# A change to a kernel

A Trainium2 kernel in raw Bass. Each change is traced through the code before it is run; then its result is given, and at the end why.

## The inputs

From the reference program:

~~~python
kernel_name = 'mk_gps_d1_gnn_r16_8e442d'
~~~

The reference program's inputs, by name, type and shape:

~~~text
x: float32 [3125, 256]
src: int32 [50000]
dst: int32 [50000]
edge_type_3: int32 [50000]
L0_gnn_conv_w: float32 [3, 3, 256, 256]
L0_gnn_gru_wih: float32 [3, 768, 256]
L0_gnn_gru_whh: float32 [3, 768, 256]
L0_gnn_gru_bih: float32 [3, 768]
L0_gnn_gru_bhh: float32 [3, 768]
L0_gnn_ln_gamma: float32 [256]
L0_gnn_ln_beta: float32 [256]
L0_mix_Wqkv: float32 [768, 256]
L0_mix_bqkv: float32 [768]
L0_mix_Wproj: float32 [256, 256]
L0_mix_bproj: float32 [256]
L0_mix_temperature: float32 [1, 8, 1, 1]
L0_ffn_Wg: float32 [256, 8]
L0_ffn_bg: float32 [8]
L0_ffn_W1: float32 [8, 256, 1024]
L0_ffn_b1: float32 [8, 1024]
L0_ffn_W2: float32 [8, 1024, 256]
L0_ffn_b2: float32 [8, 256]
~~~

## The kernel

This version passes the check below. Parts that the changes do not touch are left out, as marked.

~~~python
import concourse.bass as bass
from concourse import mybir
from contextlib import ExitStack
F32 = mybir.dt.float32
F16 = mybir.dt.float16
BF16 = mybir.dt.bfloat16
I16 = mybir.dt.int16
I32 = mybir.dt.int32
ALU = mybir.AluOpType
ACT = mybir.ActivationFunctionType
AX = mybir.AxisListType
N, C, E = 3125, 256, 50000
STEPS, TYPES = 3, 3
P = 128
KC = C // P
PT = 112
TILES = 28
NP = PT * TILES
GW = 4 * PT
GROUPS = NP // GW
LAST = N - PT * (TILES - 1)
# ... lines 22 to 39 left out
HEADS, HD = 8, 32
ND = HD // 2 + 1
FEAT = ND * HD + HD + 1
FCH = (FEAT + P - 1) // P
FP = FCH * P
VD = HD + 1
SC = float(HD) ** 0.25
# ... lines 47 to 50 left out
def counted(eng, sem, base):
    count = [0]
    def step(ins):
        count[0] += 1
        ins.then_inc(sem, 1)
        eng.wait_ge(sem, base + count[0])
        return count[0]
    return step
def scoped(nc, ctx):
    mine = []
    def sem(name):
        mine.append(nc.alloc_semaphore(name))
        return mine[-1]
# ... lines 64 to 68 left out
def gps_layer_kernel(nc, A):
    def sb(name, shape, dt=F32):
        return nc.alloc_sbuf_tensor(name, shape, dt)
    sem = nc.alloc_semaphore
# ... lines 73 to 77 left out
    sums = nc.dram_tensor("h_sums", [NP, C], F32).ap()
# ... lines 79 to 82 left out
    ident = sb("ident", [P, P])
    ones = sb("ones", [1, 512])
# ... lines 85 to 94 left out
    with nc.Block() as block:
        @block.gpsimd
        def _(e):
            e.memset(ident[:, :], 0.0).then_inc(s_z, 1)
            e.wait_ge(s_z, 1)
            e.affine_select(out=ident[:, :], in_=ident[:, :], compare_op=ALU.not_equal, fill=1.0,
                            base=0, pattern=[[-1, P]], channel_multiplier=1).then_inc(s_c, 1)
            e.memset(ones[:, :], 1.0).then_inc(s_c, 1)
            e.iota(iota_d[:, :], [[1, DT]], base=0, channel_multiplier=0).then_inc(s_c, 1)
        @block.vector
        def _(e):
            e.wait_ge(s_c, 3)
            for t in range(TYPES):
                e.tensor_scalar(iota_keys[:, t * DT:(t + 1) * DT], iota_d[:, :], TYPEKEY * t, None, ALU.add).then_inc(cdve, 1)
            e.wait_ge(cdve, 3)
    edge_tables(nc, A, ones, keys, bases, idx0, idx1, tab)
    with nc.sbuf_tensor("acc_mix", [PT, TILES, C], F32) as acc:
        with nc.sbuf_tensor("xnT", [P, KC, NP], F32) as xnT:
# ... lines 113 to 116 left out
    with nc.sbuf_tensor("acc", [PT, TILES, C], F32) as acc:
        gnn_out(nc, A, acc, acc_rows, sums)
        ffn(nc, A, acc, ident, ones, slots_in, slots_out, out)
def edge_tables(nc, A, ones, keys, bases, idx0, idx1, tab):
    with ExitStack() as ctx:
        sem = scoped(nc, ctx)
        def sb(name, shape, dt=F32):
            return ctx.enter_context(nc.sbuf_tensor(name, shape, dt))
        def ps(name, shape):
            return ctx.enter_context(nc.psum_tensor(name, shape, F32))
# ... lines 127 to 133 left out
        low, high, span = (sb(f"e_{n}", [1, NB]) for n in ("low", "high", "span"))
# ... lines 135 to 143 left out
        with nc.Block() as block:
# ... lines 145 to 155 left out
            def _(e):
                e.memset(anti[:, :], 0.0).then_inc(e_io, 1)
                e.wait_ge(e_io, 1)
                e.affine_select(out=anti[:, :], in_=anti[:, :], compare_op=ALU.not_equal, fill=1.0,
                                base=1 - P, pattern=[[1, P]], channel_multiplier=1).then_inc(e_io, 1)
# ... lines 161 to 223 left out
def normalise(nc, tag, acc, xnT, ident, load=None, rows=None, cols=None, keep=None):
    with ExitStack() as ctx:
        sem = scoped(nc, ctx)
# ... lines 227 to 231 left out
        xr = ctx.enter_context(nc.sbuf_tensor(f"{tag}_xr", [PT, 2, C], F32))
        pt = [ctx.enter_context(nc.psum_tensor(f"{tag}_pt{i}", [P, KC, 256], F32)) for i in range(2)]
        n_z, n_in, n_d, n_v, n_s, n_x, n_t, n_c, n_o, n_g, n_l, n_b = (sem(f"norm_{tag}_{n}") for n in (
            "zeroed", "loaded", "dve", "var", "std", "rows", "turned", "copied", "stored", "high", "low", "stats"))
        with nc.Block() as block:
            @block.vector
            def _(e):
# ... lines 239 to 241 left out
                with e.Fori(0, TILES) as i:
                    e.bn_stats(stats[:, bass.ds(i, 1), :].rearrange("p a c -> p (a c)"), acc[:, bass.ds(i, 1), :].rearrange("p a c -> p (a c)")).then_inc(n_b, 1)
# ... lines 244 to 249 left out
                e.sem_inc(n_v, 1)
                e.wait_ge(n_s, 1)
                step(e.reciprocal(rstd[:, :], std[:, :]))
                with e.Fori(0, TILES // 2) as pair:
                    i = pair * 2
                    for b in range(2):
# ... lines 256 to 258 left out
                        e.tensor_scalar(xr[:, b, :], acc[:, bass.ds(i + b, 1), :].rearrange("p a c -> p (a c)"),
                                        mv[:, bass.ds(i + b, 1), 0], rstd[:, bass.ds(i + b, 1)],
                                        ALU.subtract, ALU.mult).then_inc(n_x, 1)
                        if rows is not None:
                            e.wait_ge(n_g, i + b + 1)
                            e.tensor_tensor(gm[:, bass.ds(i + b, 1), C:2 * C].rearrange("p a c -> p (a c)"), xr[:, b, :],
                                            gm[:, bass.ds(i + b, 1), 0:C].rearrange("p a c -> p (a c)"), ALU.subtract).then_inc(n_l, 1)
            @block.scalar
            def _(e):
                e.wait_ge(n_v, 1)
                e.activation(std[:, :], rstd[:, :], ACT.Sqrt).then_inc(n_s, 1)
                if keep is not None:
                    e.sem_inc(n_g, 2)
                with e.Fori(0, TILES // 2) as pair:
                    i = pair * 2
                    for b in range(2):
                        e.wait_ge(n_x, i + b + 1)
                        if rows is not None:
                            e.activation(gm[:, bass.ds(i + b, 1), 0:C].rearrange("p a c -> p (a c)"), xr[:, b, :], ACT.Copy).then_inc(n_g, 1)
                        if keep is not None:
                            e.activation(keep[:, bass.ds(i + b, 1), :].rearrange("p a c -> p (a c)"), xr[:, b, :], ACT.Copy).then_inc(n_g, 1)
                        e.wait_ge(n_t, i + b + 3)
                        e.activation(xnT[:, :, bass.ds((i + b) * PT, PT)], pt[b][:, :, 0:PT], ACT.Copy).then_inc(n_c, 1)
            @block.tensor
            def _(e):
                e.sem_inc(n_c, 2)
                e.sem_inc(n_t, 2)
                with e.Fori(0, TILES // 2) as pair:
                    i = pair * 2
                    for b in range(2):
                        e.wait_ge(n_x, i + b + 1)
                        e.wait_ge(n_c, i + b + 1)
                        for k in range(KC):
                            last = e.transpose(pt[b][:, k, 0:PT], xr[:, b, k * P:(k + 1) * P], ident[0:PT, 0:PT])
                        last.then_inc(n_t, 1)
            @block.sync
            def _(e):
                if load is not None:
                    n = PT * (TILES - 1)
                    e.dma_start(acc[:, 0:TILES - 1, :], load[0:n, :].rearrange("(i p) c -> p i c", p=PT)).then_inc(n_in, 16)
                    e.wait_ge(n_z, 1)
                    e.dma_start(acc[0:LAST, TILES - 1, :], load[n:N, :]).then_inc(n_in, 16)
                    e.wait_ge(n_l, TILES)
                    e.dma_start(rows.rearrange("(i p) c -> p i c", p=PT), gm[:, :, :]).then_inc(n_o, 16)
                    e.wait_ge(n_c, TILES + 2)
                    e.dma_start(cols, xnT[:, :, :]).then_inc(n_o, 16)
                    e.wait_ge(n_o, 32)
def mix(nc, A, acc, xnT, ident, ones):
    with ExitStack() as ctx:
        m_parts = ctx.enter_context(nc.sbuf_tensor("moments", [P, HEADS * FCH, 3, VD], BF16))
        qT = [ctx.enter_context(nc.sbuf_tensor(f"q_cols{i}", [P, KC, NP], F16)) for i in range(2)]
        mix_moments(nc, A, xnT, ident, ones, m_parts, qT)
        yo = ctx.enter_context(nc.sbuf_tensor("mix_y", [PT, TILES, C], F32))
        mix_queries(nc, ident, m_parts, qT, yo)
        mix_project(nc, A, acc, ident, ones, yo)
def mix_moments(nc, A, xnT, ident, ones, m_parts, qT):
    with ExitStack() as ctx:
        sem = scoped(nc, ctx)
        def sb(name, shape, dt=F32):
# ... lines 318 to 509 stand in the diff
                step(e.tensor_tensor(M[:, :, :], M[:, :, :], m_parts[:, :, 0, :], ALU.subtract))
                step(e.tensor_copy(m_parts[:, :, 1, :], M[:, :, :]))
                step(e.tensor_tensor(m_parts[:, :, 2, :], M[:, :, :], m_parts[:, :, 1, :], ALU.subtract))
def mix_queries(nc, ident, m_parts, qT, yo):
    with ExitStack() as ctx:
        sem = scoped(nc, ctx)
        def sb(name, shape, dt=F32):
            return ctx.enter_context(nc.sbuf_tensor(f"mq_{name}", shape, dt))
        def ps(name, shape):
            return ctx.enter_context(nc.psum_tensor(f"mq_{name}", shape, F32))
        HPC = P // HD
        wrap = sb("wrap", [P, HPC, HD + HD // 2])
        sel = sb("sel", [P, HPC, FP], F16)
        rep = sb("rep", [P, HPC, P], F16)
        ones_row = sb("ones_row", [1, GW], F16)
        one_rows = sb("one_rows", [1, P], F16)
        a = [sb(f"a{b}", [P, GW]) for b in range(2)]
        F = [sb(f"F{c}", [P, GW]) for c in range(FCH)]
        zero = sb("zero", [1, P], F16)
        zero_y = sb("zero_y", [1, 4 * 3 * VD], F16)
        Fh = [[sb(f"Fh{b}{c}", [P, GW], F16) for c in range(FCH)] for b in range(2)]
        Fl = [[sb(f"Fl{b}{c}", [P, GW], F16) for c in range(FCH)] for b in range(2)]
        yr = sb("yr", [PT, 4, 1])
        ysum = sb("ysum", [PT, 4, VD])
        pa = ps("pa", [P, GW])
        pb = [ps(f"pb{c}", [P, GW]) for c in range(FCH)]
        py = [ps(f"py{b}", [PT, 4, 3, VD]) for b in range(2)]
        S = {n: sem(f"mq_{n}") for n in ("set", "ready", "a", "a_out", "b", "feat", "f_hi", "f_lo", "f_lo_pool", "y", "recip", "y_out")}
        TURNS = GROUPS * HEADS
        ON_POOL = (0, 1, 3)
        ON_DVE = [c for c in range(FCH) if c not in ON_POOL]
        def rows(c):
            return 2 * HD if c == FCH - 1 else P
        def turns(body, lead):
            def run(e):
                if lead:
                    lead(e, 0, 0)
                with e.Fori(0, TURNS // 2 - 1) as p:
                    for b in range(2):
                        body(e, p * 2 + b, b, True)
                body(e, TURNS - 2, 0, True)
                body(e, TURNS - 1, 1, False)
            return run
        with nc.Block() as block:
            @block.vector
            def _(e):
                step = counted(e, S["set"], 0)
                for hh in range(HPC):
                    step(e.tensor_copy(wrap[:, hh, 0:HD], ident[:, hh * HD:(hh + 1) * HD]))
                    step(e.tensor_copy(wrap[:, hh, HD:HD + HD // 2], ident[:, hh * HD:hh * HD + HD // 2]))
                step(e.memset(sel[:, :, :], 0.0))
                w4 = wrap[:, :, :].ap
                win = bass.AP(wrap[:, :, :].tensor, wrap[:, :, :].offset, [list(w4[0]), [HD + HD // 2, HPC], [1, ND], [1, HD]])
# ... lines 563 to 574 left out
                e.sem_inc(S["ready"], 1)
                e.sem_inc(S["f_lo"], len(ON_DVE))
                e.sem_inc(S["feat"], FCH + 1)
                e.sem_inc(S["y_out"], 2)
                def low(e, w, b, c):
                    e.wait_ge(S["f_hi"], w * FCH + c + 1 + FCH)
                    e.wait_ge(S["y"], w + 1)
                    e.tensor_tensor(Fl[b][c][0:rows(c), :], F[c][0:rows(c), :], Fh[b][c][0:rows(c), :], ALU.subtract).then_inc(S["f_lo"], 1)
                def features(e, w, b):
                    e.wait_ge(S["a_out"], w + 2)
                    for c in range(FCH):
                        u = w * FCH + c
                        e.wait_ge(S["b"], u + 1)
                        e.wait_ge(S["f_hi"], u + 1)
                        if c in ON_POOL:
                            e.wait_ge(S["f_lo_pool"], w * len(ON_POOL) + ON_POOL.index(c) + 1)
                        else:
                            e.wait_ge(S["f_lo"], w * len(ON_DVE) + ON_DVE.index(c) + 1)
                        e.tensor_tensor(F[c][0:rows(c), :], a[b][0:rows(c), :], pb[c][0:rows(c), :], ALU.mult).then_inc(S["feat"], 1)
# ... lines 594 to 611 left out
            def _(e):
                e.sem_inc(S["a_out"], 1)
                e.sem_inc(S["f_hi"], FCH)
                def high(e, w, b):
# ... lines 616 to 622 left out
                def body(e, w, b, more):
                    if more:
                        high(e, w + 1, 1 - b)
                turns(body, high)(e)
            @block.gpsimd
            def _(e):
                e.sem_inc(S["f_lo_pool"], len(ON_POOL))
                def low(e, w, b):
                    for c in ON_POOL:
                        e.wait_ge(S["f_hi"], w * FCH + c + 1 + FCH)
                        e.wait_ge(S["y"], w + 1)
                        e.tensor_tensor(Fl[b][c][0:rows(c), :], F[c][0:rows(c), :], Fh[b][c][0:rows(c), :], ALU.subtract).then_inc(S["f_lo_pool"], 1)
                def body(e, w, b, more):
                    if more:
                        low(e, w + 1, 1 - b)
                turns(body, low)(e)
            @block.tensor
            def _(e):
# ... lines 641 to 645 left out
                def factor(e, w, bank, s, o, last_chunk):
                    g, h = w // HEADS, w % HEADS
                    for i in range(2):
                        mm = e.matmul(bank[:, :], s[:, bass.ds(h % HPC, 1), o:o + P].rearrange("p a c -> p (a c)"),
                                      qT[i][:, bass.ds(h // HPC, 1), bass.ds(g * GW, GW)].rearrange("p a c -> p (a c)"),
                                      start=(i == 0), stop=(i == 1 and not last_chunk))
                    if last_chunk:
                        mm = e.matmul(bank[:, :], one_rows[:, :], ones_row[:, :], start=False, stop=True)
# ... lines 654 to 657 left out
                def multiply(e, w, b, c):
# ... lines 659 to 667 left out
                    for t in range(4):
                        for f, parts in ((Fh, 3), (Fl, 2)):
                            mm = e.matmul(py[b][:, t, 0:parts, :].rearrange("p i e -> p (i e)"), f[b][c][:, t * PT:(t + 1) * PT],
# ... lines 671 to 677 left out
                def body(e, w, b, more):
                    if more:
                        vector(e, w + 1, 1 - b)
                    for c in range(FCH):
                        if more:
                            rotated(e, w + 1, 1 - b, c)
                        mm = multiply(e, w, b, c)
                    mm.then_inc(S["y"], 1)
                turns(body, lead)(e)
def mix_project(nc, A, acc, ident, ones, yo):
    with ExitStack() as ctx:
        sem = scoped(nc, ctx)
        def sb(name, shape, dt=F32):
            return ctx.enter_context(nc.sbuf_tensor(f"mp_{name}", shape, dt))
        def ps(name, shape):
            return ctx.enter_context(nc.psum_tensor(f"mp_{name}", shape, F32))
# ... lines 694 to 699 left out
        S = {n: sem(f"mp_{n}") for n in ("in", "ys", "turned", "yT", "sum", "added")}
        PAIRS = TILES // 2
        def tiles(body):
            def run(e):
                with e.Fori(0, PAIRS - 1) as p:
                    for b in range(2):
                        body(e, p * 2 + b, b, True)
                body(e, TILES - 2, 0, True)
                body(e, TILES - 1, 1, False)
            return run
        with nc.Block() as block:
            @block.sync
            def _(e):
                e.dma_start(wp[:, :, :], A["WprojT"].rearrange("(k p) n -> p k n", p=P)).then_inc(S["in"], 16)
                e.dma_start(bp[:, :], A["L0_mix_bproj"].rearrange("(a n) -> a n", a=1)).then_inc(S["in"], 16)
            @block.scalar
            def _(e):
# ... lines 717 to 719 left out
                def body(e, i, b, more):
                    if more:
                        turn(e, i + 1, 1 - b)
                    e.wait_ge(S["turned"], i + 3)
                    e.wait_ge(S["sum"], i + 1)
                    e.activation(yT[b][:, :, :], pt[b][:, :, :], ACT.Copy).then_inc(S["yT"], 1)
# ... lines 726 to 728 left out
            def _(e):
                e.sem_inc(S["turned"], 2)
                e.sem_inc(S["sum"], 2)
                e.wait_ge(S["in"], 32)
                def turn(e, i, b):
                    e.wait_ge(S["ys"], i + 1)
                    e.wait_ge(S["yT"], i + 1)
                    for k in range(KC):
                        mm = e.transpose(pt[b][:, k, :], ys[b][:, k * P:(k + 1) * P], ident[0:PT, 0:PT])
                    mm.then_inc(S["turned"], 1)
                def body(e, i, b, more):
# ... lines 740 to 749 left out
            def _(e):
                e.sem_inc(S["yT"], 2)
                e.sem_inc(S["added"], 2)
                def body(e, i, b, more):
                    e.wait_ge(S["sum"], i + 3)
                    r = acc[:, bass.ds(i, 1), :].rearrange("p a c -> p (a c)")
                    e.tensor_tensor(r, r, po[b][:, :], ALU.add).then_inc(S["added"], 1)
                tiles(body)(e)
def gnn_weights(nc, A, products, acc, acc_rows):
    with ExitStack() as ctx:
        sem = scoped(nc, ctx)
        wm = ctx.enter_context(nc.sbuf_tensor("gw_wm", [P, TYPES, STEPS, KC, C], F32))
        wi = ctx.enter_context(nc.sbuf_tensor("gw_wi", [P, TYPES, KC, 3 * C], F32))
# ... lines 763 to 810 left out
        def sb(name, shape, dt=F32):
            return ctx.enter_context(nc.sbuf_tensor(f"g_{name}", shape, dt))
# ... lines 813 to 821 left out
        B["at"] = sb("at", [1, NB], I32)
# ... lines 823 to 831 left out
        sem = scoped(nc, ctx)
        def sb(name, shape, dt=F32):
            return ctx.enter_context(nc.sbuf_tensor(f"g{s}_{name}", shape, dt))
        def ps(name, shape):
            return ctx.enter_context(nc.psum_tensor(f"g{s}_{name}", shape, F32))
        names = ("w_in", "b_in", "set", "onehot", "batch", "added", "tables", "paced", "cleared", "ended", "pr", "pz", "pi", "ph", "r", "z", "t1", "t2", "n", "d",
                 "dz", "hnew", "turn", "rows_hi", "rows_lo", "hsum", "row_store", "col_store", "base_in")
        S = {n: sem(f"g{s}_{n}") for n in names}
# ... lines 840 to 843 left out
        rT, zT, t1, nT, dT, shift, at = B["rT"], B["zT"], B["t1"], B["nT"], B["dT"], B["shift"], B["at"]
        base = sb("base", [P, KC, GW]) if last_step else None
# ... lines 846 to 1077 left out
                    e.tensor_tensor(brz[:, :, :], bi[:, :, :], bh[:, :, :], ALU.add).then_inc(S["set"], 1)
                else:
                    e.sem_inc(S["set"], 1)
# ... lines 1081 to 1109 left out
        sem = scoped(nc, ctx)
        def sb(name, shape, dt=F32):
            return ctx.enter_context(nc.sbuf_tensor(f"go_{name}", shape, dt))
        gm = sb("sums", [PT, TILES, C])
# ... lines 1114 to 1124 left out
            def _(e):
                e.dma_start(gm[:, :, :], sums.rearrange("(i p) c -> p i c", p=PT)).then_inc(o_gm, 16)
                e.dma_start(gam[:, :], A["L0_gnn_ln_gamma"].rearrange("(a c) -> a c", a=1).to_broadcast([PT, C])).then_inc(o_in, 16)
                e.dma_start(bet[:, :], A["L0_gnn_ln_beta"].rearrange("(a c) -> a c", a=1).to_broadcast([PT, C])).then_inc(o_in, 16)
                e.dma_start(acc[:, :, :], acc_rows.rearrange("(i p) c -> p i c", p=PT)).then_inc(o_acc, 16)
            @block.scalar
            def _(e):
                e.wait_ge(o_v, 1)
                e.activation(std[:, :], rstd[:, :], ACT.Sqrt).then_inc(o_s, 1)
# ... lines 1134 to 1174 left out
        sem = scoped(nc, ctx)
        def sb(name, shape, dt=F32):
            return ctx.enter_context(nc.sbuf_tensor(f"fg_{name}", shape, dt))
        wg, bg = sb("wg", [P, KC, XPT]), sb("bg", [1, XPT])
        none = sb("none", [P, C])
        xs = [sb(f"xs{b}", [P, KC, PT]) for b in range(2)]
# ... lines 1181 to 1201 left out
            def _(e):
                e.iota(io_i[:, :], [[1, XPT]], base=0, channel_multiplier=0).then_inc(f_io, 1)
# ... lines 1204 to 1249 left out
        sem = scoped(nc, ctx)
        def sb(name, shape, dt=F32):
            return ctx.enter_context(nc.sbuf_tensor(f"fr_{name}", shape, dt))
        io_i, io = sb("io_i", [PT, XPT], I32), sb("io", [PT, XPT])
        before = sb("before", [PT, PT])
        column = sb("column", [PT, 1])
# ... lines 1256 to 1258 left out
        run = sb("run", [1, TILES + 1, XPT])
        count_i, count = sb("count_i", [1, XPT], I32), sb("count", [1, XPT])
        start = sb("start", [1, XPT + 1])
        base = sb("base", [1, XPT])
        offset = sb("offset", [1, TILES, XPT])
# ... lines 1264 to 1313 left out
            def _(e):
                e.wait_ge(r_taken, 1)
                flat = taken[:, :, :].rearrange("p t x -> p (t x)")
                e.matmul(pc[:, :], column[:, :], flat, start=True, stop=True).then_inc(r_count, 1)
                e.matmul(pr[:, :], before[:, :], flat, start=True, stop=False)
                e.wait_ge(r_off, 1)
                e.matmul(pr[:, :], ones[0:1, 0:PT], offset[:, :, :].rearrange("p t x -> p (t x)"), start=False, stop=True).then_inc(r_rank, 1)
def ffn_turn(nc, ident, slots_in, slotsT):
    with ExitStack() as ctx:
        sem = scoped(nc, ctx)
# ... lines 1324 to 1328 left out
        turned, copied = sem("ft_turned"), sem("ft_copied")
# ... lines 1330 to 1332 left out
            def _(e):
                with e.Fori(0, LOADS // 2) as pair:
                    for b in range(2):
                        n = pair * 2 + b
                        e.wait_ge(turned, n * H + H)
                        e.dma_start(xr[b][:, :, :], slots_in[bass.ds(n * PART * P, PART * P), :].rearrange("(a p) c -> p a c", p=P)).then_inc(loaded[b], 16)
# ... lines 1339 to 1353 left out
            def _(e):
                with e.Fori(0, LOADS) as n:
                    for q in range(H):
                        e.wait_ge(turned, n * H + q + 1 + 2 * H)
                        e.activation(slotsT[:, :, bass.ds(n * (PART * P) + q * 2 * P, 2 * P)], pt[q % 2][:, :, :], ACT.Copy).then_inc(copied, 1)
def ffn_experts(nc, A, slotsT, first_tile, slots_out):
    with ExitStack() as ctx:
        sem = scoped(nc, ctx)
        def sb(name, shape, dt=F32):
            return ctx.enter_context(nc.sbuf_tensor(f"f_{name}", shape, dt))
# ... lines 1364 to 1373 left out
        x_b, x_p1, x_h, x_p2, x_y, x_done = (sem(f"ffn_{n}") for n in ("bias", "hidden_sum", "hidden", "expert_sum", "rows", "expert_done"))
        NFT = SLOTS // ST
        def tiles(e, x):
            t0 = e.value_load(first_tile[0:1, x:x + 1], min_val=0, max_val=NFT - 1)
            t1 = e.value_load(first_tile[0:1, x + 1:x + 2], min_val=1, max_val=NFT)
            return e.Fori(t0, t1)
# ... lines 1380 to 1444 left out
        sem = scoped(nc, ctx)
# ... lines 1446 to 1451 left out
            def _(e):
                for n in range(2 * TILES):
                    if n >= RING:
                        e.wait_ge(used, n - RING + 1)
                    e.indirect_dma_start(y[n % RING][:, :], None, slots_out, bass.IndirectOffsetOnAxis(ap=pos[:, n % 2, n // 2:n // 2 + 1], axis=0)).then_inc(landed[n % RING], 16)
# ... lines 1457 to 1492 left out
    arrays, A = {}, {}
# ... lines 1494 to 1496 left out
        A[name] = nc.dram_tensor(f"in_{name}", a.shape, _mybir.dt.from_np(a.dtype), kind="ExternalInput").ap()
# ... lines 1498 to 1501 left out
~~~

## The check

Each version is built for the chip and then run in the instruction-level simulator with its race detector on. The run must end, and the outputs must be finite and agree with the reference within bounds. A version can fail by a data race, a semaphore race, a deadlock, NaN or inf, wrong values, a read of memory that it has not written, or a refusal by the build. The simulator fills memory that was never written with NaN and refuses most reads of bytes that still belong to an earlier tile. The race detector takes semaphore waits and drains, with what follows from them, as order. Queue order serves between TensorE's matmuls and transposes, except in the row-tile case below; on another engine it does not order a compute instruction's write after an earlier compute instruction's read, whatever the distance. It also counts as data races, when nothing orders them, two engines on one PSUM bank and 32-partition quadrant, reads included; two matmuls from different row tiles of one tiling mode into one bank and quadrant; and two Pool instructions in which different Q7 cores both read or both write the same 16 partitions, the cores being counted from each operand's start partition. A wait on an engine's compute instruction covers its earlier compute instructions. Most reads of SBUF or PSUM bytes last written under another tensor's name are refused, padding included.

## Change 1, to the kernel above

~~~diff
--- before.py
+++ after.py
@@ -318,192 +318,277 @@
             return ctx.enter_context(nc.sbuf_tensor(f"mk_{name}", shape, dt))
         def ps(name, shape):
             return ctx.enter_context(nc.psum_tensor(f"mk_{name}", shape, F32))
+        NF = ND * HD + HD
+        NW = NF + 1
+        HH = HEADS // 2
         w = sb("w", [P, KC, 3 * C])
-        wb = sb("wb", [1, 3 * C])
+        bq = sb("bq", [P, KC])
+        bq2 = sb("bq2", [KC, P])
+        bkv = sb("bkv", [3, 2 * C])
+        part = [sb(f"part{i}", [3, 2 * C], BF16) for i in range(3)]
+        left = sb("left", [3, 2 * C])
+        three = sb("three", [3, 2 * C])
+        bias3 = sb("bias3", [3, 2 * C], BF16)
+        ones3 = sb("ones3", [3, PT], BF16)
+        block_sum = sb("block_sum", [P, P // HD])
+        block_ones = sb("block_ones", [P, P // HD, HD])
         temp = sb("temp", [P, HEADS])
         tsq = sb("tsq", [P, HEADS])
         factor = sb("factor", [P, HEADS, FCH])
         M = sb("M", [P, HEADS * FCH, VD])
-        mask = sb("mask", [PT, TILES])
-        xs = [sb(f"xs{b}", [P, KC, PT]) for b in range(2)]
-        sq = sb("sq", [PT, 2 * C])
-        ss = sb("ss", [PT, 3, 2 * HEADS])
-        one = sb("one", [PT, HEADS])
-        ext = sb("ext", [PT, HEADS, HD + HD // 2])
-        qn = sb("qn", [PT, C])
-        F = sb("F", [PT, HEADS, ND * HD + HD])
-        Fh, Fl = ([sb(f"F{n}{b}", [PT, HEADS, FP], F16) for b in range(2)] for n in "hl")
-        vf, vr = sb("vf", [PT, HEADS, VD]), sb("vr", [PT, HEADS, VD])
-        v = [[sb(f"v{b}{i}", [PT, HEADS, VD], BF16) for i in range(3)] for b in range(2)]
-        zero = sb("zero", [P, 15 * VD])
-        pqk = [ps(f"pqk{b}", [PT, 2 * C]) for b in range(2)]
-        pv = [ps(f"pv{b}", [PT, C]) for b in range(2)]
-        pm = [ps(f"pm{i}", [P, 15 * VD]) for i in range(3)]
-        pqt = ps("pqt", [P, KC, PT])
-        S = {n: sem(f"mk_{n}") for n in ("in", "set", "vset", "dve", "pool", "xs", "proj", "pfree", "sq", "ss", "sqrt", "qn", "qt",
-                                         "q_hi", "q_lo", "feat", "f_hi", "f_lo", "f_lo_pool", "vf", "v_parts", "mm", "out")}
-        NF = ND * HD + HD
-        H2 = HEADS // 2
-        PAIRS = TILES // 2
-        def tiles(body):
-            def run(e):
-                with e.Fori(0, PAIRS - 1) as p:
-                    for b in range(2):
-                        body(e, p * 2 + b, b, True)
-                body(e, TILES - 2, 0, True)
-                body(e, TILES - 1, 1, False)
-            return run
-        def ext_window():
-            a = ext[:, :, :].ap
-            return bass.AP(ext[:, :, :].tensor, ext[:, :, :].offset, [list(a[0]), [HD + HD // 2, HEADS], [1, ND], [1, HD]])
+        mask = sb("mask", [PT, 1])
+        one = sb("one", [PT, HEADS, 1])
+        qc = [sb(f"qc{b}", [P, GW]) for b in range(2)]
+        qs = [sb(f"qs{b}", [P, GW]) for b in range(2)]
+        qr = [sb(f"qr{b}", [P, GW]) for b in range(2)]
+        qn = [sb(f"qn{b}", [P, GW]) for b in range(2)]
+        sq = [sb(f"sq{b}", [PT, C]) for b in range(2)]
+        ss = [sb(f"ss{b}", [PT, 3, HEADS]) for b in range(2)]
+        ext = [sb(f"ext{b}", [PT, HEADS, HD + HD // 2]) for b in range(2)]
+        F = [sb(f"F{b}", [PT, HEADS, NW]) for b in range(2)]
+        vf = [sb(f"vf{b}", [PT, HEADS, VD]) for b in range(2)]
+        sums = sb("sums", [P, 5 * 512])
+        pm = [ps(f"pm{i}", [P, 512]) for i in range(5)]
+        pkv = [ps(f"pkv{b}", [PT, 2 * C]) for b in range(2)]
+        S = {n: sem(f"mk_{n}") for n in ("in", "zero", "mask", "set", "biased", "bq_sum", "bq", "q_sum", "q_out", "q_norm", "q_root", "q_dve", "q_new", "q_hi", "q_lo",
+                                         "kv", "sq", "v", "ss", "root", "small", "ext", "wrap", "linear", "feat", "mm", "sums", "turned", "out")}
+        QT = GROUPS * KC
+        def column(h, f):
+            return (h // 2) * NW + f
+        def pieces(h):
+            a, b = column(h, 0), column(h, NW)
+            cut = (a // 512 + 1) * 512
+            return ((a, cut), (cut, b))
         with nc.Block() as block:
             @block.sync
             def _(e):
                 e.dma_start(w[:, :, :], A["WqkvT"].rearrange("(k p) n -> p k n", p=P)).then_inc(S["in"], 16)
-                e.dma_start(wb[:, :], A["L0_mix_bqkv"].rearrange("(a n) -> a n", a=1)).then_inc(S["in"], 16)
+                e.dma_start(bq2[:, :], A["L0_mix_bqkv"][0:C].rearrange("(k p) -> k p", p=P)).then_inc(S["in"], 16)
+                e.dma_start(bkv[:, :], A["L0_mix_bqkv"][C:3 * C].rearrange("(a n) -> a n", a=1).to_broadcast([3, 2 * C])).then_inc(S["in"], 16)
                 e.dma_start(temp[:, :], A["L0_mix_temperature"].rearrange("a h b c -> (a b c) h").to_broadcast([P, HEADS])).then_inc(S["in"], 16)
             @block.gpsimd
             def _(e):
-                e.memset(mask[:, :], 1.0 / N).then_inc(S["set"], 1)
+                e.memset(mask[:, :], 1.0 / N).then_inc(S["zero"], 1)
+                e.wait_ge(S["zero"], 1)
+                e.affine_select(out=mask[:, :], in_=mask[:, :], compare_op=ALU.is_ge, fill=0.0, base=LAST - 1,
+                                pattern=[[0, 1]], channel_multiplier=-1).then_inc(S["mask"], 1)
+            @block.tensor
+            def _(e):
+                def project(i):
+                    if i >= 2:
+                        e.wait_ge(S["sq"], i - 1)
+                        e.wait_ge(S["v"], i - 1)
+                        e.wait_ge(S["ext"], i - 1)
+                    for k in range(KC):
+                        e.matmul(pkv[i % 2][:, :], xnT[:, k, i * PT:(i + 1) * PT], w[:, k, C:3 * C], start=(k == 0), stop=False)
+                    e.matmul(pkv[i % 2][:, :], ones3[:, :], bias3[:, :], start=False, stop=True).then_inc(S["kv"], 1)
+                def query(n):
+                    g, m = n // KC, n % KC
+                    if n >= 2:
+                        e.wait_ge(S["q_out"], 2 * (n - 1))
+                    for k in range(KC):
+                        mm = e.matmul(pm[n % 2][:, 0:GW], w[:, k, m * P:(m + 1) * P], xnT[:, k, g * GW:(g + 1) * GW], start=(k == 0), stop=(k == KC - 1))
+                    mm.then_inc(S["q_sum"], 1)
+                def norm(n):
+                    e.wait_ge(S["q_out"], 2 * (n + 1))
+                    if n >= 2:
+                        e.wait_ge(S["q_root"], n - 1)
+                    e.matmul(pm[2 + n % 2][:, 0:GW], block_ones[:, :, :].rearrange("p a b -> p (a b)"), qs[n % 2][:, :], start=True, stop=True).then_inc(S["q_norm"], 1)
+                e.wait_ge(S["in"], 16 * 4)
+                e.matmul(pm[4][:, 0:KC], bq2[:, :], ident[0:KC, 0:KC], start=True, stop=True).then_inc(S["bq_sum"], 1)
                 e.wait_ge(S["set"], 1)
-                m = mask[:, TILES - 1:TILES]
-                e.affine_select(out=m, in_=m, compare_op=ALU.is_ge, fill=0.0, base=LAST - 1,
-                                pattern=[[0, 1]], channel_multiplier=-1).then_inc(S["set"], 1)
-                e.sem_inc(S["v_parts"], 1)
-                e.wait_ge(S["vset"], 1)
-                none = zero[0:PT, 0:HEADS * VD].rearrange("p (h e) -> p h e", h=HEADS)
-                e.sem_inc(S["f_lo_pool"], 1)
-                def body(e, i, b, more):
-                    n = 3 * i
-                    e.wait_ge(S["vf"], i + 1)
-                    e.wait_ge(S["mm"], i + 1)
-                    e.tensor_tensor(v[b][0][:, :, :], vf[:, :, :], none, ALU.subtract).then_inc(S["pool"], 1)
-                    e.wait_ge(S["pool"], n + 1)
-                    e.tensor_tensor(vr[:, :, :], vf[:, :, :], v[b][0][:, :, :], ALU.subtract).then_inc(S["pool"], 1)
-                    e.wait_ge(S["pool"], n + 2)
-                    e.tensor_tensor(v[b][1][:, :, :], vr[:, :, :], none, ALU.subtract).then_inc(S["pool"], 1)
-                    e.wait_ge(S["pool"], n + 3)
-                    e.tensor_tensor(v[b][2][:, :, :], vr[:, :, :], v[b][1][:, :, :], ALU.subtract).then_inc(S["v_parts"], 1)
-                    e.wait_ge(S["f_hi"], 2 * i + 2)
-                    e.tensor_tensor(Fl[b][:, H2:HEADS, 0:NF], F[:, H2:HEADS, :], Fh[b][:, H2:HEADS, 0:NF], ALU.subtract).then_inc(S["f_lo_pool"], 1)
-                tiles(body)(e)
+                for n in range(QT):
+                    query(n)
+                    if n:
+                        norm(n - 1)
+                norm(QT - 1)
+                e.wait_ge(S["biased"], 1)
+                project(0)
+                project(1)
+                e.wait_ge(S["q_root"], QT)
+                for i in range(TILES):
+                    e.wait_ge(S["v"], i + 1)
+                    e.wait_ge(S["linear"], i + 1)
+                    e.wait_ge(S["feat"], i + 1)
+                    for h in range(0, HEADS, 2):
+                        for half in range(2):
+                            for d in range(2):
+                                a, b = pieces(h + d)[half]
+                                f = a - column(h + d, 0)
+                                mm = e.matmul(pm[a // 512][64 * d:64 * d + VD, a % 512:a % 512 + b - a], vf[i % 2][:, h + d, :], F[i % 2][:, h + d, f:f + b - a],
+                                              start=(i == 0 and a % 512 == 0), stop=(i == TILES - 1), skip_group_check=True)
+                    mm.then_inc(S["mm"], 1)
+                    if i + 2 < TILES:
+                        project(i + 2)
+                e.wait_ge(S["sums"], 10)
+                for m in range(3):
+                    for j in range(min(15, HEADS * FCH - 15 * m)):
+                        h, c = (15 * m + j) // FCH, (15 * m + j) % FCH
+                        r = 64 * (h % 2)
+                        o = column(h, c * P)
+                        mm = e.matmul(pm[m][:, j * VD:(j + 1) * VD], sums[r:r + VD, o:o + P], ident[r:r + VD, r:r + VD], start=(j == 0), stop=True, skip_group_check=True)
+                    mm.then_inc(S["turned"], 1)
             @block.scalar
             def _(e):
-                def load_x(e, i, b):
-                    e.wait_ge(S["proj"], i + 1)
-                    e.activation(xs[b][:, :, :], xnT[:, :, bass.ds(i * PT, PT)], ACT.Copy).then_inc(S["xs"], 1)
-                def body(e, i, b, more):
-                    e.wait_ge(S["proj"], i + 3)
-                    e.activation(sq[:, :], pqk[b][:, :], ACT.Square).then_inc(S["sq"], 1)
+                def query(n):
+                    m = n % KC
+                    e.wait_ge(S["q_sum"], n + 1)
+                    if n >= 2:
+                        e.wait_ge(S["q_norm"], n - 1)
+                        e.wait_ge(S["q_new"], n - 1)
+                    e.activation(qs[n % 2][:, :], pm[n % 2][:, 0:GW], ACT.Square, bias=bq[:, m:m + 1]).then_inc(S["q_out"], 1)
+                    e.activation(qc[n % 2][:, :], pm[n % 2][:, 0:GW], ACT.Identity, bias=bq[:, m:m + 1]).then_inc(S["q_out"], 1)
+                def root(n):
+                    e.wait_ge(S["q_norm"], n + 1)
+                    if n >= 2:
+                        e.wait_ge(S["q_new"], n - 1)
+                    e.activation(qr[n % 2][:, :], pm[2 + n % 2][:, 0:GW], ACT.Sqrt, scale=1.0 / (16 * SC * SC)).then_inc(S["q_root"], 1)
+                def high(n):
+                    g, m = n // KC, n % KC
+                    e.wait_ge(S["q_new"], n + 1)
+                    e.activation(qT[0][:, m, g * GW:(g + 1) * GW], qn[n % 2][:, :], ACT.Copy).then_inc(S["q_hi"], 1)
+                def spread(i):
+                    e.wait_ge(S["kv"], i + 1)
+                    if i >= 2:
+                        e.wait_ge(S["ss"], i - 1)
+                        e.wait_ge(S["mm"], i - 1)
+                    e.activation(sq[i % 2][:, :], pkv[i % 2][:, 0:C], ACT.Square).then_inc(S["sq"], 1)
+                    v = pkv[i % 2][:, C:2 * C].rearrange("p (h d) -> p h d", h=HEADS)
+                    if i < TILES - 1:
+                        e.activation(vf[i % 2][:, :, 1:VD], v, ACT.Copy, scale=1.0 / N).then_inc(S["v"], 1)
+                    else:
+                        e.wait_ge(S["mask"], 1)
+                        e.activation(vf[i % 2][:, :, 1:VD], v, ACT.Identity, scale=mask[:, 0:1])
+                        e.activation(vf[i % 2][:, :, 0:1], one[:, :, :], ACT.Identity, scale=mask[:, 0:1]).then_inc(S["v"], 1)
+                def scale(i):
                     e.wait_ge(S["ss"], i + 1)
-                    e.activation(ss[:, 1, :], ss[:, 0, :], ACT.Sqrt).then_inc(S["sqrt"], 1)
-                    if more:
-                        load_x(e, i + 1, 1 - b)
-                    e.wait_ge(S["mm"], i + 1)
-                    for half in range(2):
-                        e.wait_ge(S["feat"], 2 * i + half + 1)
-                        hs = slice(half * H2, (half + 1) * H2)
-                        e.activation(Fh[b][:, hs, 0:NF], F[:, hs, :], ACT.Copy).then_inc(S["f_hi"], 1)
-                    e.wait_ge(S["qt"], i + 2)
-                    e.activation(qT[0][:, :, bass.ds(i * PT, PT)], pqt[:, :, :], ACT.Copy).then_inc(S["q_hi"], 1)
-                load_x(e, 0, 0)
-                tiles(body)(e)
-            @block.tensor
-            def _(e):
-                e.sem_inc(S["proj"], 2)
-                e.sem_inc(S["qt"], 1)
-                e.sem_inc(S["mm"], 2)
-                e.wait_ge(S["in"], 16 * 3)
-                e.wait_ge(S["vset"], 1)
-                for m in range(3):
-                    e.matmul(pm[m][:, :], zero[:, 0:P], zero[:, :], start=True, stop=False, skip_group_check=True)
-                def project(e, i, b):
-                    e.wait_ge(S["xs"], i + 1)
-                    e.wait_ge(S["pfree"], i + 1)
-                    for o, bank, n in ((0, pqk[b], 2 * C), (2 * C, pv[b], C)):
-                        for k in range(KC):
-                            e.matmul(bank[:, :], xs[b][:, k, :], w[:, k, o:o + n], start=(k == 0), stop=False)
-                        mm = e.matmul(bank[:, :], ones[0:1, 0:PT], wb[:, o:o + n], start=False, stop=True)
-                    mm.then_inc(S["proj"], 1)
-                def body(e, i, b, more):
-                    e.wait_ge(S["qn"], i + 1)
-                    e.wait_ge(S["q_lo"], i + 1)
-                    for k in range(KC):
-                        mm = e.transpose(pqt[:, k, :], qn[:, k * P:(k + 1) * P], ident[0:PT, 0:PT])
-                    mm.then_inc(S["qt"], 1)
-                    if more:
-                        project(e, i + 1, 1 - b)
-                    e.wait_ge(S["f_lo"], i + 1)
-                    e.wait_ge(S["f_lo_pool"], i + 2)
-                    e.wait_ge(S["v_parts"], i + 2)
-                    for u in range(HEADS * FCH):
-                        h, c, j = u // FCH, u % FCH, u % 15
-                        for f, parts in ((Fh[b], v[b]), (Fl[b], v[b][0:2])):
-                            for part in parts:
-                                mm = e.matmul(pm[u // 15][:, j * VD:(j + 1) * VD], f[:, h, c * P:(c + 1) * P], part[:, h, :],
-                                              start=False, stop=False, skip_group_check=True)
-                    mm.then_inc(S["mm"], 1)
-                project(e, 0, 0)
-                tiles(body)(e)
+                    e.activation(ss[i % 2][:, 1, :], ss[i % 2][:, 0, :], ACT.Sqrt, scale=1.0 / (16 * SC * SC)).then_inc(S["root"], 1)
+                def copies(i):
+                    e.wait_ge(S["ext"], i + 1)
+                    e.activation(ext[i % 2][:, :, HD:HD + HD // 2], ext[i % 2][:, :, 0:HD // 2], ACT.Copy).then_inc(S["wrap"], 1)
+                    e.activation(F[i % 2][:, :, ND * HD:NF], ext[i % 2][:, :, 0:HD], ACT.Copy).then_inc(S["linear"], 1)
+                e.wait_ge(S["bq"], 1)
+                for n in range(QT + 2):
+                    if n < QT:
+                        query(n)
+                    if 0 < n <= QT:
+                        root(n - 1)
+                    if n > 1:
+                        high(n - 2)
+                spread(0)
+                scale(0)
+                for i in range(TILES):
+                    if i + 1 < TILES:
+                        spread(i + 1)
+                    copies(i)
+                    if i + 1 < TILES:
+                        scale(i + 1)
+                for m in range(5):
+                    e.wait_ge(S["mm"], TILES)
+                    e.activation(sums[0:VD, m * 512:min((m + 1) * 512, HH * NW)], pm[m][0:VD, 0:min(512, HH * NW - m * 512)], ACT.Copy).then_inc(S["sums"], 1)
             @block.vector
             def _(e):
-                step = counted(e, S["vset"], 0)
-                step(e.memset(zero[:, :], 0.0))
-                step(e.memset(one[:, :], 1.0))
-                for f in Fh + Fl:
-                    step(e.memset(f[:, :, NF:FP], 0.0))
-                for f in Fh:
-                    step(e.memset(f[:, :, NF:NF + 1], 1.0))
-                e.wait_ge(S["in"], 16 * 3)
+                step = counted(e, S["small"], 0)
+                for hh in range(P // HD):
+                    step(e.tensor_reduce(block_sum[:, hh:hh + 1], ident[:, hh * HD:(hh + 1) * HD], AX.X, ALU.add))
+                step(e.tensor_copy(block_ones[:, :, :], block_sum[:, :].unsqueeze(2).to_broadcast([P, P // HD, HD])))
+                e.sem_inc(S["set"], 1)
+                e.wait_ge(S["bq_sum"], 1)
+                e.tensor_copy(bq[:, :], pm[4][:, 0:KC]).then_inc(S["bq"], 1)
+                e.memset(sums[:, :], 0.0)
+                e.memset(one[:, :, :], 1.0)
+                e.memset(ones3[:, :], 1.0)
+                for b in range(2):
+                    e.memset(vf[b][:, :, 0:1], 1.0 / N)
+                    e.memset(F[b][:, :, NF:NW], 1.0)
+                e.wait_ge(S["in"], 16 * 4)
+                step(e.tensor_copy(part[0][:, :], bkv[:, :]))
+                step(e.tensor_tensor(left[:, :], bkv[:, :], part[0][:, :], ALU.subtract))
+                step(e.tensor_copy(part[1][:, :], left[:, :]))
+                step(e.tensor_tensor(left[:, :], left[:, :], part[1][:, :], ALU.subtract))
+                step(e.tensor_copy(part[2][:, :], left[:, :]))
+                step(e.tensor_scalar(three[:, :], part[0][:, :], ident[0:3, 0:1], None, ALU.mult))
+                step(e.scalar_tensor_tensor(out=three[:, :], in0=part[1][:, :], scalar=ident[0:3, 1:2], in1=three[:, :], op0=ALU.mult, op1=ALU.add))
+                step(e.scalar_tensor_tensor(out=bias3[:, :], in0=part[2][:, :], scalar=ident[0:3, 2:3], in1=three[:, :], op0=ALU.mult, op1=ALU.add))
+                e.sem_inc(S["biased"], 1)
                 step(e.tensor_tensor(tsq[:, :], temp[:, :], temp[:, :], ALU.mult))
                 step(e.tensor_scalar(factor[:, :, :], tsq[:, :].unsqueeze(2).to_broadcast([P, HEADS, FCH]), 1.0 / 16, None, ALU.mult))
                 for c in (0, FCH - 1):
                     step(e.tensor_scalar(factor[0:HD, :, c], factor[0:HD, :, c], 0.5, None, ALU.mult))
                 step(e.tensor_scalar(factor[HD:2 * HD, :, FCH - 1], temp[HD:2 * HD, :], SC ** 2, None, ALU.mult))
-                step(e.memset(factor[2 * HD:3 * HD, :, FCH - 1], 16 * SC ** 4))
-                e.wait_ge(S["set"], 2)
-                e.sem_inc(S["pfree"], 2)
-                e.sem_inc(S["q_lo"], 1)
-                KS = 7
-                def body(e, i, b, more):
-                    step = counted(e, S["dve"], KS * i)
+                step(e.memset(factor[2 * HD:P, :, FCH - 1], 0.0))
+                step(e.memset(factor[2 * HD:2 * HD + 1, :, FCH - 1], 16 * SC ** 4))
+                def query(n):
+                    g, m = n // KC, n % KC
+                    q = counted(e, S["q_dve"], 2 * n)
+                    e.wait_ge(S["q_root"], n + 1)
+                    q(e.tensor_scalar(qr[n % 2][:, :], qr[n % 2][:, :], 1e-12 / (4 * SC * SC), None, ALU.max))
+                    q(e.reciprocal(qr[n % 2][:, :], qr[n % 2][:, :]))
+                    if n >= 2:
+                        e.wait_ge(S["q_hi"], n - 1)
+                        e.wait_ge(S["q_lo"], n - 1)
+                    e.wait_ge(S["q_out"], 2 * (n + 1))
+                    e.tensor_tensor(qn[n % 2][:, :], qc[n % 2][:, :], qr[n % 2][:, :], ALU.mult).then_inc(S["q_new"], 1)
+                def low(n):
+                    g, m = n // KC, n % KC
+                    e.wait_ge(S["q_hi"], n + 1)
+                    e.tensor_tensor(qT[1][:, m, g * GW:(g + 1) * GW], qn[n % 2][:, :], qT[0][:, m, g * GW:(g + 1) * GW], ALU.subtract).then_inc(S["q_lo"], 1)
+                def squares(i):
                     e.wait_ge(S["sq"], i + 1)
-                    e.tensor_reduce(ss[:, 0, :], sq[:, :].rearrange("p (h d) -> p h d", h=2 * HEADS), AX.X, ALU.add).then_inc(S["ss"], 1)
-                    e.wait_ge(S["v_parts"], i + 1)
-                    e.tensor_scalar(vf[:, :, 1:VD], pv[b][:, :].rearrange("p (h d) -> p h d", h=HEADS), mask[:, bass.ds(i, 1)], None, ALU.mult)
-                    e.tensor_scalar(vf[:, :, 0:1], one[:, :].unsqueeze(2), mask[:, bass.ds(i, 1)], None, ALU.mult).then_inc(S["vf"], 1)
-                    e.wait_ge(S["sqrt"], i + 1)
-                    step(e.tensor_scalar(ss[:, 2, 0:HEADS], ss[:, 1, 0:HEADS], SC, 1e-12, ALU.mult, ALU.max))
-                    step(e.tensor_scalar(ss[:, 2, HEADS:2 * HEADS], ss[:, 1, HEADS:2 * HEADS], 1e-12, None, ALU.max))
-                    step(e.reciprocal(ss[:, 2, :], ss[:, 2, :]))
-                    step(e.tensor_scalar(ss[:, 2, 0:HEADS], ss[:, 2, 0:HEADS], 4 * SC * SC, None, ALU.mult))
-                    step(e.tensor_scalar(ss[:, 2, HEADS:2 * HEADS], ss[:, 2, HEADS:2 * HEADS], 4 * SC, None, ALU.mult))
-                    e.wait_ge(S["qt"], i + 1)
-                    e.tensor_tensor(qn[:, :].rearrange("p (h d) -> p h d", h=HEADS), pqk[b][:, 0:C].rearrange("p (h d) -> p h d", h=HEADS),
-                                    ss[:, 2, 0:HEADS].unsqueeze(2).to_broadcast([PT, HEADS, HD]), ALU.mult).then_inc(S["qn"], 1)
-                    step(e.tensor_tensor(ext[:, :, 0:HD], pqk[b][:, C:2 * C].rearrange("p (h d) -> p h d", h=HEADS),
-                                         ss[:, 2, HEADS:2 * HEADS].unsqueeze(2).to_broadcast([PT, HEADS, HD]), ALU.mult))
-                    e.sem_inc(S["pfree"], 1)
-                    step(e.tensor_copy(ext[:, :, HD:HD + HD // 2], ext[:, :, 0:HD // 2]))
-                    win = ext_window()
-                    for half in range(2):
-                        if half:
-                            e.wait_ge(S["f_lo_pool"], i + 1)
-                        hs = slice(half * H2, (half + 1) * H2)
-                        e.tensor_copy(F[:, hs, ND * HD:NF], ext[:, hs, 0:HD])
-                        for h in range(half * H2, (half + 1) * H2):
-                            ins = e.tensor_tensor(F[:, h, 0:ND * HD].rearrange("p (d j) -> p d j", d=ND),
-                                                  ext[:, h, 0:HD].unsqueeze(1).to_broadcast([PT, ND, HD]), win[:, h, :, :], ALU.mult)
+                    if i >= 2:
+                        e.wait_ge(S["ext"], i - 1)
+                    e.tensor_reduce(ss[i % 2][:, 0, :], sq[i % 2][:, :].rearrange("p (h d) -> p h d", h=HEADS), AX.X, ALU.add).then_inc(S["ss"], 1)
+                def inverse(i):
+                    r = counted(e, S["out"], 2 * i)
+                    e.wait_ge(S["root"], i + 1)
+                    r(e.tensor_scalar(ss[i % 2][:, 2, :], ss[i % 2][:, 1, :], 1e-12 / (4 * SC), None, ALU.max))
+                    r(e.reciprocal(ss[i % 2][:, 2, :], ss[i % 2][:, 2, :]))
+                def extend(i):
+                    if i >= 2:
+                        e.wait_ge(S["feat"], i - 1)
+                        e.wait_ge(S["linear"], i - 1)
+                    e.wait_ge(S["kv"], i + 1)
+                    e.tensor_tensor(ext[i % 2][:, :, 0:HD], pkv[i % 2][:, 0:C].rearrange("p (h d) -> p h d", h=HEADS),
+                                    ss[i % 2][:, 2, :].unsqueeze(2).to_broadcast([PT, HEADS, HD]), ALU.mult).then_inc(S["ext"], 1)
+                def features(i, h):
+                    x = ext[i % 2]
+                    a = x[:, :, :].ap
+                    W = HD + HD // 2
+                    turned = bass.AP(x[:, :, :].tensor, x[:, h:h + 1, :].offset, [list(a[0]), [W, 2], [1, ND], [1, HD]])
+                    if h == 0:
+                        e.wait_ge(S["wrap"], i + 1)
+                        if i >= 2:
+                            e.wait_ge(S["mm"], i - 1)
+                    ins = e.tensor_tensor(F[i % 2][:, h:h + 2, 0:ND * HD].rearrange("p h (d j) -> p h d j", d=ND),
+                                          x[:, h:h + 2, 0:HD].unsqueeze(2).to_broadcast([PT, 2, ND, HD]), turned, ALU.mult)
+                    if h == HEADS - 2:
                         ins.then_inc(S["feat"], 1)
-                    e.wait_ge(S["f_hi"], 2 * i + 1)
-                    e.tensor_tensor(Fl[b][:, 0:H2, 0:NF], F[:, 0:H2, :], Fh[b][:, 0:H2, 0:NF], ALU.subtract).then_inc(S["f_lo"], 1)
-                    e.wait_ge(S["q_hi"], i + 1)
-                    e.tensor_tensor(qT[1][:, :, bass.ds(i * PT, PT)], pqt[:, :, :], qT[0][:, :, bass.ds(i * PT, PT)], ALU.subtract).then_inc(S["q_lo"], 1)
-                tiles(body)(e)
-                e.wait_ge(S["mm"], TILES + 2)
-                step = counted(e, S["out"], 0)
+                for n in range(QT + 1):
+                    if n < QT:
+                        query(n)
+                    if n:
+                        low(n - 1)
+                squares(0)
+                inverse(0)
+                extend(0)
+                for i in range(TILES):
+                    if i + 1 < TILES:
+                        squares(i + 1)
+                    features(i, 0)
+                    features(i, 2)
+                    if i + 1 < TILES:
+                        inverse(i + 1)
+                    features(i, 4)
+                    if i + 1 < TILES:
+                        extend(i + 1)
+                    features(i, 6)
+                for m in range(5):
+                    e.wait_ge(S["mm"], TILES)
+                    e.tensor_copy(sums[64:64 + VD, m * 512:min((m + 1) * 512, HH * NW)], pm[m][64:64 + VD, 0:min(512, HH * NW - m * 512)]).then_inc(S["sums"], 1)
+                step = counted(e, S["out"], 2 * TILES)
                 for m in range(3):
                     n = min(15, HEADS * FCH - 15 * m)
+                    e.wait_ge(S["turned"], m + 1)
                     step(e.tensor_copy(M[:, 15 * m:15 * m + n, :], pm[m][:, 0:n * VD].rearrange("p (u e) -> p u e", e=VD)))
                 step(e.tensor_tensor(M[:, :, :], M[:, :, :], factor[:, :, :].rearrange("p h c -> p (h c)").unsqueeze(2).to_broadcast([P, HEADS * FCH, VD]), ALU.mult))
                 step(e.tensor_copy(m_parts[:, :, 0, :], M[:, :, :]))
~~~

### Trace

1. The diff is one hunk, the body of `mix_moments`.
- Buffers: `Fh/Fl/v` splits go. New: `bq, bq2, bkv, part, bias3, ones3, block_ones, qc/qs/qr/qn`, double `sq/ss/ext/F/vf`, `sums` [128, 2560]. PSUM: `pm` five banks, `pkv` two.
- Sync: four DMAs on `in`. Pool: `mask` [112,1] only.
- TensorE: `query`, `norm`, `project`, fp32 moment matmuls at partitions 0 and 64, then turning matmuls from `sums` into `pm[0..2]`.
- ScalarE: `query/root/high`, `spread/scale/copies`, copy of `pm[m][0:33]` to `sums`.
- VectorE: set-up, `query/low`, `squares/inverse/extend/features`, copy of `pm[m][64:97]`, the `M` copies.

2. Constants. ND=17, NF=576, NW=577, FCH=5, VD=33, GW=448, GROUPS=7, QT=14, HH·NW=2308. PSUM is 7 banks of 8.

3. SBUF bytes per partition. Here: `w` 6144, `bq2` 512, `bkv/left/three` 6144, `part` 3072, `bias3` 1024, `ones3` 224, `block_ones` 512, `M` 5280, q buffers 8×1792=14336, `sq` 2048, `ext` 3072, `F` 2×18464=36928, `vf` 2112, `sums` 10240, small ones under 1000: about 92.5 KB. The removed `F`, `Fh`, `Fl` alone were 18432+40960, and the old total was about 83 KB. Outer: `acc` 28672, `xnT` 25088, `qT` 25088, `m_parts` 7920, 86.8 KB. About 180 KB plus unprinted tensors against roughly 208 KiB; the total cannot be fully formed.

4. Semaphore `in`. Four DMAs give 64; TensorE and VectorE both wait `16 * 4`, the full count. ScalarE reads `bq` only after `S["bq"]`. TensorE's `bq2` matmul reads `ident`, written in an earlier block. The set-up memsets (`sums`, `one`, `ones3`, `vf`, `F`) carry no increment, but the later `step` waits cover them and precede `sem_inc(S["biased"])`, which TensorE waits on before `project(0)`. ScalarE's write of `sums` follows `mm`, hence `biased`.

5. Query phase. `query(2)` on TensorE waits `q_out>=2`, both ScalarE reads of `pm[0]` for n=0. `norm(n)` waits `q_out>=2(n+1)` and `q_root>=n-1` for its bank. ScalarE's rewrite of `qs/qc` waits `q_norm` and `q_new>=n-1`. VectorE's `qn` rewrite waits `q_hi`, `q_lo>=n-1`. ScalarE order q0, q1, root0, q2 (needs `q_new>=1`, from VectorE `query(0)` after root0), root1, high0: no cycle. The moment matmuls reuse `pm[0..3]` after `q_root>=14`; `pm[4]` was read into `bq`, which ScalarE waited on first. This phase is ordered.

6. Do ScalarE and VectorE meet on `pkv[i%2]`? ScalarE `spread(i)` reads `pkv[:,0:C]` (increment `sq`), then reads `pkv[:,C:2C]` (increment `v`): one bank, partitions 0–111. VectorE `extend(i)` reads `pkv[:,0:C]`. It follows `inverse(i)`, which waits `root>=i+1`. `scale(i)` is issued on ScalarE after `spread(i)`, so that wait covers both reads. TensorE `project(i+2)` waits `sq`, `v`, `ext>=i+1`. The bank has one user at a time.

7. Same-engine reuse. `squares(i)` rewrites `ss[:,0]`, read by ScalarE `scale(i-2)`; `inverse(i-2)` waited `root`, earlier on VectorE. `scale(i)` rewrites `ss[:,1]`, read by `inverse(i-2)`; it waits `ss>=i+1`, and `squares(i)` waited `ext>=i-1`. `inverse(i)` rewrites `ss[:,2]` after that same `ext` wait. `copies(i)` rewrites `ext[:,:,32:48]`: `ext>=i+1` follows `feat>=i-1`. It also rewrites `F[:,:,544:576]`, read by matmuls of tile i-2: `spread(i)` earlier on ScalarE waited `mm>=i-1`. `extend(i)` waits `linear>=i-1`, covering `wrap`. `out` runs 0..56 over 28 tiles and the tail's base is `2 * TILES`=56, consistent.

8. Progress. ScalarE `spread(2)` needs `kv>=3` and `mm>=1`; `copies(0)` precedes it, VectorE finishes `features(0,6)` after `extend(1)` (needs `root>=2` from `scale(1)`, issued before `spread(2)`). No deadlock.

9. Moment accumulation. Pieces per pair: (0,512),(512,577); (577,1024),(1024,1154); (1154,1536),(1536,1731); (1731,2048),(2048,2308). At i=0 `start` is set for a=0, 512, 1024, 1536, 2048, each the first write in its bank for d=0 and d=1. The Trainium skill, "PSUM — Partial Sum Buffer", states that `first_mm` clears bits over the bank only on quadrants written: d=0 covers quadrants 0–1, d=1 quadrants 2–3. Later pairs (577, 1154, 1731) find clear bits in disjoint columns and overwrite. All use contraction 112 at row 0, one row tile. The final copies use different quadrants on ScalarE and VectorE.

10. Turning matmuls. `r = 64 * (h % 2)`; the operands `sums[r:r + VD, o:o + P]` and `ident[r:r + VD, r:r + VD]` start at partition 0 or 64 with contraction 33. The Trainium skill, "TensorE: Matmul & The Clock Gate", takes the row tile position from the operands' start partition, and warns that matmuls in distinct row groups run concurrently. For m=0: j=0..4 is h=0 (row 0), j=5..9 is h=1 (row 64), j=10..14 is h=2 (row 0). All write `pm[0][:, j*33:(j+1)*33]`, all 128 partitions, so every quadrant of one bank. Between j=4 and j=5 stands no wait and no increment; `turned` is attached only to j=14. Both have the same shape (K=33, M=128), so the same tiling mode. The check grants no queue order across row tiles and counts two such matmuls into one bank and quadrant as a race. The pair j=4, j=5 is unordered, as are j=9, j=10, m=1 (h=3,4,5) and m=2 (h=6,7). The `skip_group_check=True` flag adds no wait.

11. Remaining places. The largest `o` is 1731+512=2243, ending 2371, inside 2560 and zeroed by the memset past 2308. Chunk 4 rows above 64 pick up the next pair's columns, finite, and multiplied by `factor` zeros from `memset(factor[2 * HD:P…], 0.0)`. The turning matmuls overwrite `pm[0..2]` after `sums>=10`, the full count from both engines. `M` copies wait `turned>=m+1`. The bias matmul is bf16 by bf16 inside an fp32 group; the three parts sit one per partition via `ident[0:3, k]` scalars, all starting at partition 0.

12. Weighing. Steps 4 to 9 closed with a named wait each, so the run should reach the turning matmuls. There, step 10 shows alternate row tiles writing one PSUM bank with no wait, on every schedule. A build refusal for space or an operand remains a lesser possibility. The forecast is a data race on `pm[0]` between j=4 and j=5.

Verdict before the run: it fails with a data race (chance of passing: 10 in 100).

### Result

The version failed with a data race.

~~~text
PsumBankConflict: PSUM bank conflict (core 0): PE WRITE(mk_pm0) and the earlier PE WRITE(mk_pm0) both use PSUM bank 0, partitions 0-31, and nothing orders them: the earlier instruction is PE instruction #657 and engine PE is only synchronized with PE instructions through #652. PSUM collision: two Tensor Engine matmuls from different row tiles (stationary operands at SBUF partitions 0 and 64, tiling mode 64x128) write the same PSUM bank quadrant (partitions 0-127 and 0-127) without ordering. The PE array runs different row tiles of one tiling mode concurrently; on trn2 this is NRT error 1004 (PSUM_COLLISION) at 4 or more fp32 columns per matmul and silently wrong sums at 1-2 columns.
Prior Instruction I-1306 :  PE Matmult out=[dt.float32@mk_pm0_set+132:[[512, 128], [1, 33]]] in=[dt.float32@ident_set:[[128, 33], [1, 33]], dt.float32@mk_sums_set+512:[[2560, 33], [1, 128]]] start_tensor_calc=False stop_tensor_calc=True tile_size=(64, 128) tile_position=(0, 0) 
Current Instruction I-1307 :  PE Matmult out=[dt.float32@mk_pm0_set+165:[[512, 128], [1, 33]]] in=[dt.float32@ident_set+8256:[[128, 33], [1, 33]], dt.float32@mk_sums_set+163840:[[2560, 33], [1, 128]]] start_tensor_calc=False stop_tensor_calc=True tile_size=(64, 128) tile_position=(64, 0) 
~~~

## Trying a fix

Step 10 found this. I-1306 is j=4, offset 132, operands at partition 0; I-1307 is j=5, offset 165, operands at partition 64. Both write `pm[0]`. A repair must complete one head's matmuls before the next head's row tile starts.

~~~diff
--- before.py
+++ after.py
@@ -426,7 +426,10 @@
                         h, c = (15 * m + j) // FCH, (15 * m + j) % FCH
                         r = 64 * (h % 2)
+                        if h and c == 0:
+                            e.wait_ge(S["turned"], h)
                         o = column(h, c * P)
                         mm = e.matmul(pm[m][:, j * VD:(j + 1) * VD], sums[r:r + VD, o:o + P], ident[r:r + VD, r:r + VD], start=(j == 0), stop=True, skip_group_check=True)
-                    mm.then_inc(S["turned"], 1)
+                        if c == FCH - 1:
+                            mm.then_inc(S["turned"], 1)
             @block.scalar
             def _(e):
@@ -589,5 +592,5 @@
                 for m in range(3):
                     n = min(15, HEADS * FCH - 15 * m)
-                    e.wait_ge(S["turned"], m + 1)
+                    e.wait_ge(S["turned"], min((15 // FCH) * (m + 1), HEADS))
                     step(e.tensor_copy(M[:, 15 * m:15 * m + n, :], pm[m][:, 0:n * VD].rearrange("p (u e) -> p u e", e=VD)))
                 step(e.tensor_tensor(M[:, :, :], M[:, :, :], factor[:, :, :].rearrange("p h c -> p (h c)").unsqueeze(2).to_broadcast([P, HEADS * FCH, VD]), ALU.mult))
~~~

Each head's last matmul now increments `turned`, and TensorE waits for h increments before head h, so every switch between partitions 0 and 64 is ordered. VectorE waits for 3, 6 and 8, the heads that fill each bank. Later increments follow the counted ones through TensorE's own waits, so no semaphore race is expected. The remaining risk is a fault after this point, in the `M` copies or the values, which the first run never reached. Chance of passing: 86 in 100.

The patched version passed the check.

The pass confirms that the new order closes the race and that nothing behind it fails; the patched version was not run on a chip. It cures the fault. "A repair must complete" is too strong: a separate bank for each row tile would also serve. The bank rule alone does not call for the waits at heads 3 and 6, where the bank changes.

## Why change 1 failed

The rule stands in the check and in the Trainium skill, "PSUM — Partial Sum Buffer": different row tiles of one tiling mode may not write one bank and quadrant unordered. Before the change, the `pm` matmuls took all operands from partition 0 in one row tile, so queue order served. The fault is one for a chip too: each matmul writes 33 fp32 columns, and error 1004 was measured at 4 or more.

The trace in hindsight. The forecast was right. Step 10 decided it. One figure in step 3 is false: "the old total was about 83 KB"; the earlier version's buffers in `mix_moments`, those the diff keeps (`w`, `temp`, `tsq`, `factor`, `M`) included, add up to 88108 bytes. It did not affect the verdict. Step 3's overall total rested on unprinted tensors. The version built and ran, which settles step 12's doubt about a refusal for space or an operand. Step 12 says that steps 4 to 9 "closed with a named wait each", which is not so of step 9: it names no wait and rests on the zero region, disjoint columns and quadrants. The patched version changes only the turning loop and VectorE's wait on it, and its pass agrees with what steps 4 to 9 conclude. The further pairs of step 10 (j=9 and j=10, m=1, m=2) are not reported; the patch's waits order them as well.

To carry over. Where a change makes matmul operands with a short contraction start at different SBUF partitions, check whether any two of those matmuls from different row tiles write the same PSUM bank and quadrant with nothing that orders them. TensorE queue order does not cover different row tiles of one tiling mode, even at disjoint columns.
